# Layer 1 expert mixing: the first partial product moves from the Vector engine to the Scalar engine, with renumbered step counts and a reordered layer 2 finish

A Trainium2 kernel in raw Bass, reviewed for correctness before it was run.

## The reference

~~~python
import numpy as np
import jax
import jax.numpy as jnp
def _softmax(x, axis=-1):
    return jax.nn.softmax(x, axis=axis)
def _gelu(x):
    return jax.nn.gelu(x, approximate=True)
def _silu(x):
    return jax.nn.silu(x)
def _sigmoid(x):
    return jax.nn.sigmoid(x)
def _layernorm(x, axis=-1, eps=1e-05):
    m = jnp.mean(x, axis=axis, keepdims=True)
    v = jnp.var(x, axis=axis, keepdims=True)
    return (x - m) / jnp.sqrt(v + eps)
def _scatter_add(tgt, idx, src, axis=0):
    return tgt.at[idx].add(src)
def _segment_sum(src, seg, n):
    return jax.ops.segment_sum(src, seg, n)
kernel_name = 'mk_cond_resid_d4_seqx_r4_b1aca9'
def setup_inputs(seed: int=0):
    np.random.seed(seed)
    _w = jnp.asarray
    def _rec_inputs():
        import jax
        import jax.numpy as jnp
        _rk = jax.random.key(seed)
        x = 7.22e-05 + 1 * jax.random.normal(jax.random.fold_in(_rk, 1), (64, 64, 256), jnp.float32)
        _lenS = 64 - jax.random.randint(jax.random.fold_in(_rk, 7), (64,), 0, max(1, 64 // 4) + 1, jnp.int32)
        _lenS2 = 64 - jax.random.randint(jax.random.fold_in(_rk, 8), (64,), 0, max(1, 64 // 4) + 1, jnp.int32)
        cond_8 = -0.104238 + 1.01173 * jax.random.normal(jax.random.fold_in(_rk, 11), (64, 8), jnp.float32)
        return (x, cond_8)
    x, cond_8 = _rec_inputs()
    def _L0_cond_setup():
        import jax, jax.numpy as jnp
        import numpy as np
        TOP_K = 2
        NUM_MOE_LAYERS = 12
        def _gemma_mlp(x, gate_w, up_w, down_w):
            g = jnp.einsum('bsh,hi->bsi', x, gate_w)
            u = jnp.einsum('bsh,hi->bsi', x, up_w)
            return jnp.einsum('bsi,ih->bsh', jax.nn.gelu(g, approximate=True) * u, down_w)
        key = jax.random.key(seed)
        ks = jax.random.split(key, 8)
        B, S, H, I, E = (32, 64, 256, 1024, 8)
        std = 0.02
        return {'x': jax.random.normal(ks[0], (B, S, H), jnp.float32), 'router_logits': jax.random.normal(ks[1], (B, E), jnp.float32), 'skill_gate': jax.random.normal(ks[2], (E, H, I), jnp.float32) * std, 'skill_up': jax.random.normal(ks[3], (E, H, I), jnp.float32) * std, 'skill_down': jax.random.normal(ks[4], (E, I, H), jnp.float32) * std, 'shared_gate': jax.random.normal(ks[5], (H, I), jnp.float32) * std, 'shared_up': jax.random.normal(ks[6], (H, I), jnp.float32) * std, 'shared_down': jax.random.normal(ks[7], (I, H), jnp.float32) * std}
    _L0_cond_all = _L0_cond_setup()
    _L0_cond_in = {k: v for k, v in _L0_cond_all.items() if k in ('skill_gate', 'skill_up', 'skill_down', 'shared_gate', 'shared_up', 'shared_down')}
    del _L0_cond_all
    def _L1_cond_setup():
        import jax, jax.numpy as jnp
        import numpy as np
        key = jax.random.key(seed)
        k1, k2, k3, k4, k5 = jax.random.split(key, 5)
        B, N, T, O, G = (32, 64, 256, 256, 8)
        x = jax.random.normal(k1, (B, N, T), dtype=jnp.float32)
        y = jax.random.uniform(k2, (B, G), dtype=jnp.float32)
        weight = jax.random.normal(k3, (G, O, T), dtype=jnp.float32) * (1.0 / np.sqrt(T))
        mask = jax.random.uniform(k4, (O, T), dtype=jnp.float32)
        bias = jax.random.normal(k5, (O,), dtype=jnp.float32)
        return {'x': x, 'y': y, 'weight': weight, 'mask': mask, 'bias': bias}
    _L1_cond_all = _L1_cond_setup()
    _L1_cond_in = {k: v for k, v in _L1_cond_all.items() if k in ('weight', 'mask', 'bias')}
    del _L1_cond_all
    def _L2_cond_setup():
        import jax, jax.numpy as jnp
        import numpy as np
        R = 16
        ALPHA = 32.0
        SCALING = ALPHA / R
        key = jax.random.key(seed)
        ks = jax.random.split(key, 6)
        B, T, C, O, E = (16, 375, 256, 256, 8)
        x = jax.random.normal(ks[0], (B, T, C), dtype=jnp.float32)
        w = jax.random.uniform(ks[1], (B, E), dtype=jnp.float32)
        W_base = jax.random.normal(ks[2], (O, C), dtype=jnp.float32) * 0.02
        b_base = jax.random.normal(ks[3], (O,), dtype=jnp.float32) * 0.02
        As = jax.random.normal(ks[4], (E, R, C), dtype=jnp.float32) * 0.02
        Bs = jax.random.normal(ks[5], (E, O, R), dtype=jnp.float32) * 0.02
        return {'x': x, 'w': w, 'W_base': W_base, 'b_base': b_base, 'As': As, 'Bs': Bs}
    _L2_cond_all = _L2_cond_setup()
    _L2_cond_in = {k: v for k, v in _L2_cond_all.items() if k in ('W_base', 'b_base', 'As', 'Bs')}
    del _L2_cond_all
    def _L3_cond_setup():
        import jax, jax.numpy as jnp
        import numpy as np
        B, S, D = (16, 512, 256)
        E, H = (8, 512)
        key = jax.random.key(seed)
        ks = jax.random.split(key, 8)
        scale = 0.02
        x = jax.random.normal(ks[0], (B, S, D), dtype=jnp.float32)
        opcode_onehot = jax.random.uniform(ks[1], (B, E), dtype=jnp.float32)
        W_up = jax.random.normal(ks[2], (E, H, D), dtype=jnp.float32) * scale
        b_up = jnp.zeros((E, H), dtype=jnp.float32)
        W_gate = jax.random.normal(ks[3], (E, H, D), dtype=jnp.float32) * scale
        b_gate = jnp.zeros((E, H), dtype=jnp.float32)
        W_down = jax.random.normal(ks[4], (E, D, H), dtype=jnp.float32) * scale
        b_down = jnp.zeros((E, D), dtype=jnp.float32)
        return {'x': x, 'opcode_onehot': opcode_onehot, 'W_up': W_up, 'b_up': b_up, 'W_gate': W_gate, 'b_gate': b_gate, 'W_down': W_down, 'b_down': b_down}
    _L3_cond_all = _L3_cond_setup()
    _L3_cond_in = {k: v for k, v in _L3_cond_all.items() if k in ('W_up', 'b_up', 'W_gate', 'b_gate', 'W_down', 'b_down')}
    del _L3_cond_all
    return {'x': x, 'cond_8': cond_8, 'L0_cond_skill_gate': _L0_cond_in['skill_gate'], 'L0_cond_skill_up': _L0_cond_in['skill_up'], 'L0_cond_skill_down': _L0_cond_in['skill_down'], 'L0_cond_shared_gate': _L0_cond_in['shared_gate'], 'L0_cond_shared_up': _L0_cond_in['shared_up'], 'L0_cond_shared_down': _L0_cond_in['shared_down'], 'L1_cond_weight': _L1_cond_in['weight'], 'L1_cond_mask': _L1_cond_in['mask'], 'L1_cond_bias': _L1_cond_in['bias'], 'L2_cond_W_base': _L2_cond_in['W_base'], 'L2_cond_b_base': _L2_cond_in['b_base'], 'L2_cond_As': _L2_cond_in['As'], 'L2_cond_Bs': _L2_cond_in['Bs'], 'L3_cond_W_up': _L3_cond_in['W_up'], 'L3_cond_b_up': _L3_cond_in['b_up'], 'L3_cond_W_gate': _L3_cond_in['W_gate'], 'L3_cond_b_gate': _L3_cond_in['b_gate'], 'L3_cond_W_down': _L3_cond_in['W_down'], 'L3_cond_b_down': _L3_cond_in['b_down']}
def reference(x, cond_8, L0_cond_skill_gate, L0_cond_skill_up, L0_cond_skill_down, L0_cond_shared_gate, L0_cond_shared_up, L0_cond_shared_down, L1_cond_weight, L1_cond_mask, L1_cond_bias, L2_cond_W_base, L2_cond_b_base, L2_cond_As, L2_cond_Bs, L3_cond_W_up, L3_cond_b_up, L3_cond_W_gate, L3_cond_b_gate, L3_cond_W_down, L3_cond_b_down):
    import jax
    import jax.numpy as jnp
    def _L0_cond_ref(x, router_logits, skill_gate, skill_up, skill_down, shared_gate, shared_up, shared_down):
        import jax, jax.numpy as jnp
        import numpy as np
        TOP_K = 2
        NUM_MOE_LAYERS = 12
        def _gemma_mlp(x, gate_w, up_w, down_w):
            g = jnp.einsum('bsh,hi->bsi', x, gate_w)
            u = jnp.einsum('bsh,hi->bsi', x, up_w)
            return jnp.einsum('bsi,ih->bsh', jax.nn.gelu(g, approximate=True) * u, down_w)
        B = x.shape[0]
        E = skill_gate.shape[0]
        rw = jax.nn.softmax(router_logits.astype(jnp.float32), axis=-1)
        w, sel = jax.lax.top_k(rw, TOP_K)
        w = w / w.sum(axis=-1, keepdims=True)
        w = w.astype(x.dtype)
        scale = 1.0 / NUM_MOE_LAYERS
        w = scale * w + (1.0 - scale) * jax.lax.stop_gradient(w)
        dense_w = jnp.zeros((B, E), x.dtype).at[jnp.arange(B)[:, None], sel].add(w)
        def step(acc, params):
            g, u, d, we = params
            return (acc + we[:, None, None] * _gemma_mlp(x, g, u, d), None)
        out, _ = jax.lax.scan(step, jnp.zeros_like(x), (skill_gate, skill_up, skill_down, dense_w.T))
        out = out + _gemma_mlp(x, shared_gate, shared_up, shared_down)
        return out
    def _L1_cond_ref(x, y, weight, mask, bias):
        import jax, jax.numpy as jnp
        import numpy as np
        masked_w = weight * mask[None, :, :]
        w_bot = jnp.einsum('bg,got->bot', y, masked_w)
        return jnp.einsum('bnt,bot->bno', x, w_bot) + bias
    def _L2_cond_ref(x, w, W_base, b_base, As, Bs):
        import jax, jax.numpy as jnp
        import numpy as np
        R = 16
        ALPHA = 32.0
        SCALING = ALPHA / R
        out = jnp.einsum('btc,oc->bto', x, W_base) + b_base
        h = jnp.einsum('btc,erc->bter', x, As)
        lora = jnp.einsum('bter,eor,be->bto', h, Bs, w)
        return out + lora * SCALING
    def _L3_cond_ref(x, opcode_onehot, W_up, b_up, W_gate, b_gate, W_down, b_down):
        import jax, jax.numpy as jnp
        import numpy as np
        B, S, D = (16, 512, 256)
        E, H = (8, 512)
        expert = jnp.argmax(opcode_onehot, axis=-1)
        wu, bu = (W_up[expert], b_up[expert])
        wg, bg = (W_gate[expert], b_gate[expert])
        wd, bd = (W_down[expert], b_down[expert])
        up = jnp.einsum('bsd,bhd->bsh', x, wu) + bu[:, None, :]
        gate = jnp.einsum('bsd,bhd->bsh', x, wg) + bg[:, None, :]
        hidden = jax.nn.silu(up) * gate
        out = jnp.einsum('bsh,bdh->bsd', hidden, wd) + bd[:, None, :]
        return out
    x = x + _L0_cond_ref(x, cond_8, L0_cond_skill_gate, L0_cond_skill_up, L0_cond_skill_down, L0_cond_shared_gate, L0_cond_shared_up, L0_cond_shared_down)
    x = x + _L1_cond_ref(x, cond_8, L1_cond_weight, L1_cond_mask, L1_cond_bias)
    x = x + _L2_cond_ref(x, cond_8, L2_cond_W_base, L2_cond_b_base, L2_cond_As, L2_cond_Bs)
    x = x + _L3_cond_ref(x, cond_8, L3_cond_W_up, L3_cond_b_up, L3_cond_W_gate, L3_cond_b_gate, L3_cond_W_down, L3_cond_b_down)
    return x
_drawn_inputs = setup_inputs
def setup_inputs(seed=0):
    import zlib
    import numpy as np
    out = dict(_drawn_inputs(seed))
    spreads = {'L3_cond_b_up': (0.0, 0.8), 'L3_cond_b_gate': (0.0, 0.8), 'L3_cond_b_down': (0.0, 0.1)}
    factors = {'L2_cond_b_base': 7.118}
    for name, (base, spread) in spreads.items():
        noise = np.random.default_rng([zlib.crc32(name.encode()), seed]).standard_normal(out[name].shape)
        drawn = base * np.exp(spread * noise) if base else spread * noise
        out[name] = jnp.asarray(drawn.astype(out[name].dtype))
    for name, factor in factors.items():
        out[name] = (out[name] * factor).astype(out[name].dtype)
    return out
~~~

## The kernel before

This version passed the check below.

Parts that the change does not touch are left out, as marked.

~~~python
from contextlib import ExitStack
import concourse.bass as bass
from concourse import mybir
F32 = mybir.dt.float32
F32R = mybir.dt.float32r
I32 = mybir.dt.int32
ALU = mybir.AluOpType
ACT = mybir.ActivationFunctionType
AX = mybir.AxisListType
P = 128
NB, S, D = 64, 64, 256
E = 8
DC = D // P
I0, I3 = 1024, 512
R, ALPHA = 16, 32.0
NSH = NB // 2
NR0 = (2 * NB + E) // 2
FIRST = 4
TURNLESS = 2 * (NSH - FIRST)
G0 = NSH + NR0
G3 = (NB + E) // 2
SLOTS0, SLOTS3 = 2 * NR0, 2 * G3
SLOTS = SLOTS0 + SLOTS3
PIECE = 1024
NRAW = 3
# ... lines 26 to 30 left out
NBIAS = 2 * I3 + D
BIASAT = NSH + EXP0 // D
NONE = NB
TOP_SCALE = 1.0 / 12
WARM_UP = 12
DMA_RING = 6144
STEP12 = 12 * E
STEP3 = STEP12 + 10
def build(nc, x, xT, cond, w0, w1, mask, b1, w2, b2, w3, b3, out):
    with ExitStack() as ctx:
        def sb(name, shape, dt=F32):
            return ctx.enter_context(nc.sbuf_tensor(name, shape, dt))
        def sem(name):
            return ctx.enter_context(nc.semaphore(name))
# ... lines 45 to 48 left out
        RS = sb("RS", [P, 4096], F32R)
        FS = sb("FS", [P, 2560])
# ... lines 51 to 55 left out
        weight0 = sb("weight0", [P, NR0])
        Y1 = sb("Y1", [P, NSH, E])
        is3 = sb("is3", [64, G3])
        place = sb("place", [1, SLOTS], I32)
# ... lines 60 to 67 left out
        XSET = [RS[:, at:at + 1024] for at in (0, 3072)]
# ... lines 69 to 80 left out
        x1 = [FS[:, 256:512], FS[:, 512:768]]
        x2 = [FS[:, 768:1024], FS[:, 1024:1280]]
        mixed = FS[:, 1280:1536]
        ranks = FS[:, 1536:1664]
        gathered = [FS[:, 0:256], FS[:, 256:512]]
# ... lines 86 to 103 left out
        bank = [ctx.enter_context(nc.psum_tensor(f"bank{k}", [P, 512], F32)) for k in range(8)]
        gate_ps, up_ps, turn_ps, out_ps = bank[0:2], bank[2:4], bank[4:6], bank[6:8]
        l1_ps, turnx_ps, turn1_ps, l2_ps, turnr_ps = bank[0:4], bank[4], bank[5], bank[6], bank[7]
        up3_ps, gate3_ps, turn3_ps, turnh_ps, out3_ps = bank[0], bank[1], bank[2], bank[3], bank[7]
        first_in = [sem(f"first_in{i}") for i in range(6)]
        first_hi, first_ready = sem("first_hi"), sem("first_ready")
        x_in_acc = sem("x_in_acc")
        cond_in, cond_wide_in = sem("cond_in"), sem("cond_wide_in")
        consts_made, bias_room, bias_in = sem("consts_made"), sem("bias_room"), sem("bias_in")
        zeros_made = sem("zeros_made")
        route_step = sem("route_step")
        route_max, route_exp, route_masks = sem("route_max"), sem("route_exp"), sem("route_masks")
        route_counts, route_slots, route_sums = sem("route_counts"), sem("route_slots"), sem("route_sums")
        route_read = sem("route_read")
        tables_ready = sem("tables_ready")
        raw_in = [sem(f"raw_in{k}") for k in range(NRAW)]
        raw_free = sem("raw_free")
        mask_in, masked = sem("mask_in"), sem("masked")
        split_step = sem("split_step")
        rows_step = sem("rows_step")
        biases_in = sem("biases_in")
        xraw_in = [sem(f"xraw_in{p}") for p in range(2)]
        xh_done, xl_done = sem("xh_done"), sem("xl_done")
        gate_done, up_done = sem("gate_done"), sem("up_done")
        gelu_done, hid_done, turn_done = sem("gelu_done"), sem("hid_done"), sem("turn_done")
        hh_done, hl_done = sem("hh_done"), sem("hl_done")
        down_done, acc_done = sem("down_done"), sem("acc_done")
        cross_done, x1_done, t1_done = sem("cross_done"), sem("x1_done"), sem("t1_done")
        x1h_done, x1l_done = sem("x1h_done"), sem("x1l_done")
        l1_done, mix_step, mix_last = sem("l1_done"), sem("mix_step"), sem("mix_last")
        mix_done = sem("mix_done")
        t2_done, x2h_done, x2l_done = sem("t2_done"), sem("x2h_done"), sem("x2l_done")
        base_done, ranks_done, turnr_done = sem("base_done"), sem("ranks_done"), sem("turnr_done")
        rh_done, rl_done, lora_done = sem("rh_done"), sem("rl_done"), sem("lora_done")
        kept_done = sem("kept_done")
        x3_done, spread_done = sem("x3_done"), sem("spread_done")
        gathered_done, t3_done = sem("gathered_done"), sem("t3_done")
        x3h_done, x3l_done, pick_done = sem("x3h_done"), sem("x3l_done"), sem("pick_done")
        up3_done, gate3_done = sem("up3_done"), sem("gate3_done")
        silu_done, hid3_done, turnh_done = sem("silu_done"), sem("hid3_done"), sem("turnh_done")
        h3h_done, h3l_done = sem("h3h_done"), sem("h3l_done")
        down3_done = sem("down3_done")
        y_done = sem("y_done")
        out_done = [sem(f"out_done{p}") for p in range(2)]
        block = ctx.enter_context(nc.Block())
        @block.sync
        def _(sp):
            def load_x(g, p, shared=False):
                for j in range(2):
                    if shared:
                        b = 2 * g + j
                    else:
                        b = sp.value_load(source0[0:1, bass.ds(2 * (g - NSH) + j, 1)], min_val=0, max_val=NB - 1)
                    dst = xraw[p].rearrange("p (c j s) -> p c j s", c=DC, j=2)[:, :, j, :]
                    sp.dma_start(dst, xT[bass.ds(b, 1)].rearrange("a p c s -> p (a c) s")).then_inc(xraw_in[p], 16)
            def home_x(pair):
                for j in range(2):
                    src = x.rearrange("(t j) s d -> t j s d", j=2)[bass.ds(2 * pair, 2), j]
                    sp.dma_start(acc[S * j:S * (j + 1), bass.ds(2 * pair, 2), :],
                                 src.rearrange("t s d -> s t d")).then_inc(x_in_acc, 16)
            def first_piece(i):
# ... lines 165 to 178 left out
            for j in range(2):
                sp.dma_start(Y1[S * j:S * (j + 1), :, :],
                             cond.rearrange("(t j) e -> j t e", j=2)[j:j + 1].broadcast_to([S, NSH, E]))\
                    .then_inc(cond_wide_in, 16)
# ... lines 183 to 197 left out
            with sp.Fori(0, G3 // 2) as pair:
                for k in range(2):
                    g = 2 * pair + k
                    sp.wait_ge(y_done, g + 1)
                    for j in range(2):
                        b = sp.value_load(dest3[0:1, bass.ds(2 * g + j, 1)], min_val=0, max_val=NB + SLOTS3 - 1)
                        sp.dma_start(out[bass.ds(b, 1)].rearrange("a s d -> (a s) d"),
                                     result[k][S * j:S * (j + 1), :]).then_inc(out_done[k], 16)
            for k in range(2):
                sp.wait_ge(out_done[k], 32 * (G3 // 2))
        @block.gpsimd
        def _(pool):
            def iota(dst, pattern, base, per_partition):
                return pool.iota(dst, pattern=pattern, base=base, channel_multiplier=per_partition,
                                 allow_small_or_imprecise_dtypes=True)
            iota(iota_slot, [[1, SLOTS0]], 0, 0)
# ... lines 214 to 324 left out
        def _(pe):
# ... lines 326 to 350 left out
            SHARED = -1
# ... lines 352 to 374 left out
            def down(g, p, h, e, n2, first=False):
# ... lines 376 to 384 left out
                for c in range(4):
                    wh, wl = weights(at + c * D, D)
                    pe.matmul(ps, chunk(hh[h], c), wh, start=(h == 0 and c == 0), stop=False)
                    pe.matmul(ps, chunk(hh[h], c), wl, start=False, stop=False)
                    mm = pe.matmul(ps, chunk(hl[h], c), wh, start=False, stop=(h == 1 and c == 3))
                mm.then_inc(down_done, 1)
            def quarter_at(q, part):
                within = 2 * D if part == 2 else 2 * P
                return (q // 2) * HALF0 + part * PIECE + (q % 2) * within
            def two_groups(xset, lo_, c):
                t = XSET[xset].rearrange("p (g k n) -> p g k n", g=2, n=P)
                return t[:, :, DC * lo_ + c, :]
            def up_gate_shared(g, xset, q):
                n2 = 2 * g + q
# ... lines 399 to 409 left out
            def down_shared(g, q):
# ... lines 411 to 414 left out
                for p in range(2):
                    for j in range(2):
                        at, tokens = quarter_at(q, 2) + j * D, chunk(hh[q % 2], 2 * j + p)
                        tokens_lo = chunk(hl[q % 2], 2 * j + p)
                        ps = out_ps[p][:, 0:D]
                        pe.matmul(ps, tokens, Wh[:, at:at + D], start=(q == 0 and j == 0), stop=False)
                        pe.matmul(ps, tokens, Wl[:, at:at + D], start=False, stop=False)
                        mm = pe.matmul(ps, tokens_lo, Wh[:, at:at + D], start=False, stop=(q == 3 and j == 1))
                mm.then_inc(down_done, 1)
            def pair_shared(g, xset, first=False):
# ... lines 425 to 438 left out
            def group(g, p, n=3, e=None, before=None, xset=1, after_shared=False):
                e = load_expert(g) if e is None else e
                up_gate(g, p, 0, e, 2 * g, first=n < 1, xset=xset)
                if after_shared:
                    down_shared(g - 2, 2)
                elif n > 0:
                    before = load_expert(g - 1) if before is None else before
                    turn(1, 2 * g - 1, first=n < 2)
# ... lines 447 to 451 left out
                if after_shared:
                    down_shared(g - 2, 3)
                elif n > 0:
                    down(g - 1, 1 - p, 1, before, 2 * g - 1, first=n < 3)
            pe.wait_ge(consts_made, 2)
# ... lines 457 to 465 left out
            with pe.Fori(0, (NSH - FIRST - 4) // 4) as four:
                pair_shared(4 * four + FIRST + 2, 0)
                pair_shared(4 * four + FIRST + 4, 1)
            pair_shared(NSH - 2, 0)
            pe.wait_ge(tables_ready, 1)
            group(NSH, 0, after_shared=True)
            group(NSH + 1, 1)
            with pe.Fori(NSH // 2 + 1, G0 // 2) as pair:
                group(2 * pair, 0)
                group(2 * pair + 1, 1)
            last = load_expert(G0 - 1)
            turn(1, 2 * G0 - 1)
            down(G0 - 1, 1, 0, last, 2 * G0 - 2)
            down(G0 - 1, 1, 1, last, 2 * G0 - 1)
            def turn_x(t, ps):
                for c in range(DC):
                    mm = pe.transpose(chunk(ps, c), chunk(t, c), ident[:, :])
                return mm
            def turn_x1(i, p, first=False):
                pe.wait_ge(x1_done, i + 1)
                if first:
                    pe.wait_ge(hl_done, 2 * G0)
                else:
                    pe.wait_ge(x1l_done, i)
                turn_x(x1[p], turn1_ps).then_inc(t1_done, 1)
            def layer1(i, p, k, first=False):
                if k == 0:
                    pe.wait_ge(x1l_done, i + 1)
                if not first:
                    if k < 3:
                        pe.wait_ge(mix_step, 8 * i + 2 * k - 5)
                    else:
                        pe.wait_ge(mix_done, i)
                at = [L1AT + c * E * D + k * 512 for c in range(DC)]
                product(l1_ps[k][:, :], [(chunk(x1h[p], c), chunk(x1l[p], c), Wh[:, at[c]:at[c] + 512],
                                          Wl[:, at[c]:at[c] + 512]) for c in range(DC)]).then_inc(l1_done, 1)
            def base(i, p, first=False):
                pe.wait_ge(x2l_done, i + 1)
                if not first:
                    pe.wait_ge(x3_done, i)
                n = D + E * R
                at = [L2AT + c * n for c in range(DC)]
                product(l2_ps[:, 0:n], [(chunk(x2h[p], c), chunk(x2l[p], c), Wh[:, at[c]:at[c] + n],
                                         Wl[:, at[c]:at[c] + n]) for c in range(DC)]).then_inc(base_done, 1)
            def turn_ranks(i, first=False):
                pe.wait_ge(ranks_done, i + 1)
                if not first:
                    pe.wait_ge(rl_done, i)
                pe.transpose(turnr_ps[:, 0:P], ranks, ident[:, :]).then_inc(turnr_done, 1)
            def lora(i):
                pe.wait_ge(rl_done, i + 1)
                at = L2AT + 3 * D
                for ah, w in ((rh, Wh), (rh, Wl), (rl, Wh)):
                    mm = pe.matmul(l2_ps[:, 0:D], ah, w[:, at:at + D], start=False, stop=(ah is rl),
                                   skip_group_check=True)
                mm.then_inc(lora_done, 1)
            def turn_x2(i, p, first=False):
                pe.wait_ge(mix_done, i + 1)
                if not first:
                    pe.wait_ge(x2l_done, i)
                turn_x(x2[p], turnx_ps).then_inc(t2_done, 1)
            pe.sem_inc(down3_done, 1)
            turn_x1(0, 0, first=True)
            pe.wait_ge(split_step, STEP3)
            pe.wait_ge(acc_done, G0)
            def step(i, p, before=True, after=True, first=False, second=False):
                layer1(i, p, 0, first=first)
                layer1(i, p, 1, first=first)
                if before and not second:
                    lora(i - 2)
                if before:
                    turn_x2(i - 1, 1 - p, first=second)
                if after:
                    turn_x1(i + 1, 1 - p)
                layer1(i, p, 2, first=first)
                if before:
                    base(i - 1, 1 - p, first=second)
                layer1(i, p, 3, first=first)
                if before:
                    turn_ranks(i - 1, first=second)
            step(0, 0, before=False, first=True)
            step(1, 1, second=True)
            with pe.Fori(1, NSH // 2 - 1) as pair:
                step(2 * pair, 0)
# ... lines 550 to 557 left out
            def turn_x3(i, p, first=False):
                pe.wait_ge(gathered_done, i + 1)
                if first:
                    pe.wait_ge(mix_done, NSH)
                else:
                    pe.wait_ge(x3l_done, i)
                turn_x(gathered[p], turn3_ps).then_inc(t3_done, 1)
            def load_expert3(i):
                return pe.value_load(turn3[0:1, bass.ds(i, 1)], min_val=0, max_val=E - 1)
            def up_gate3(i, p, e, first=False):
                at = (e % 4) * EXP3
# ... lines 569 to 589 left out
            def down3(i, p, e, first=False):
# ... lines 591 to 602 left out
                mm.then_inc(down3_done, 1)
            def step3(i, p, before=True, after=True, after2=True, first=False, second=False):
                if before:
                    e_before = load_expert3(i - 1)
# ... lines 607 to 619 left out
            step3(0, 0, before=False, first=True)
            step3(1, 1, second=True)
            with pe.Fori(1, G3 // 2 - 1) as pair:
                step3(2 * pair, 0)
# ... lines 624 to 628 left out
        def _(act):
# ... lines 630 to 633 left out
            def split_x(g, p, free=None, xset=1):
                act.wait_ge(xraw_in[p], 16 * (g - p) + 32)
                if free is not None:
                    act.wait_ge(up_done, free)
                act.activation(xh[xset][p], xraw[p], ACT.Copy).then_inc(xh_done, 1)
            def gelu(h, n2, first=False):
                act.wait_ge(gate_done, n2 + 1)
# ... lines 641 to 643 left out
            def hidden_hi(h, n2, first=False, skipped=0):
                act.wait_ge(turn_done, n2 + 1 - skipped)
                if not first:
                    act.wait_ge(down_done, n2 - 1)
                act.activation(hh[h], turn_ps[h][:, :], ACT.Copy).then_inc(hh_done, 1)
            def hidden_hi_shared(h, n2):
                act.wait_ge(hid_done, n2 + 1)
                act.wait_ge(down_done, n2 - 1)
                act.activation(hh[h], hid[h], ACT.Copy).then_inc(hh_done, 1)
            def pair_shared(g, xset, first=False, last=False):
                gelu(0, 2 * g)
# ... lines 655 to 663 left out
            def group(g, p, n=3, after=1, skipped=TURNLESS, xset=1, after_shared=False):
                gelu(0, 2 * g, first=n < 1)
                if after_shared:
                    hidden_hi_shared(1, 2 * g - 1)
                elif n > 0:
                    hidden_hi(1, 2 * g - 1, first=n < 2, skipped=skipped)
                if after == 1:
                    split_x(g + 1, 1 - p, free=None if n < 1 else 2 * g, xset=xset)
                elif after == 2:
                    for k in range(2):
                        split_x(g + 1 + k, k)
                gelu(1, 2 * g + 1, first=n < 1)
                hidden_hi(0, 2 * g, first=n < 1, skipped=skipped)
            def first_piece(i):
                act.wait_ge(first_in[i], 16)
                act.activation(Wh[:, i * PIECE:(i + 1) * PIECE], first_raw[i], ACT.Copy).then_inc(first_hi, 1)
            first_piece(0)
            split_x(0, 0, xset=0)
# ... lines 682 to 694 left out
                pair_shared(4 * four + FIRST + 2, 0)
                pair_shared(4 * four + FIRST + 4, 1)
            pair_shared(NSH - 2, 0, last=True)
            group(NSH, 0, after_shared=True)
            group(NSH + 1, 1)
            with act.Fori(NSH // 2 + 1, G0 // 2 - 1) as pair:
                group(2 * pair, 0)
                group(2 * pair + 1, 1)
            group(G0 - 2, 0)
            group(G0 - 1, 1, after=0)
            hidden_hi(1, 2 * G0 - 1, skipped=TURNLESS)
            def hi(arrived, count, dst, src, done, free=None, freed=None):
                act.wait_ge(arrived, count)
                if free is not None:
                    act.wait_ge(free, freed)
                act.activation(dst, src, ACT.Copy).then_inc(done, 1)
            def at_place(t, half, b):
                return t[half, bass.ds(b, 1), :].rearrange("p a d -> p (a d)")
            halves = (slice(0, S), slice(S, P))
            def cross_over(i, first=False):
                if not first:
                    act.wait_ge(x1_done, i)
                for j in range(2):
                    op = act.activation(cross[halves[j], :], at_place(acc, halves[1 - j], NSH + i), ACT.Copy)
                op.then_inc(cross_done, 1)
            def spread(i):
                act.wait_ge(x3_done, i + 1)
                for j in range(2):
                    op = act.activation(at_place(acc, halves[1 - j], NSH + i), at_place(acc, halves[j], i), ACT.Copy)
                op.then_inc(spread_done, 1)
            def step(i, p, before=True, after=True, after2=True, first=False, second=False, third=False):
                if before and not second:
                    hi(turnr_done, i - 1, rh, turnr_ps[:, 0:P], rh_done,
                       *((None, None) if third else (lora_done, i - 2)))
                if after2:
                    cross_over(i + 2)
                if before:
                    hi(t2_done, i, x2h[1 - p], turnx_ps[:, 0:D], x2h_done,
                       *((None, None) if second or third else (base_done, i - 2)))
                if after:
                    hi(t1_done, i + 2, x1h[1 - p], turn1_ps[:, 0:D], x1h_done,
                       *((None, None) if first else (l1_done, 4 * i)))
                if before and not second:
                    spread(i - 2)
            act.wait_ge(acc_done, G0)
            cross_over(0, first=True)
            cross_over(1)
            hi(t1_done, 1, x1h[0], turn1_ps[:, 0:D], x1h_done)
            step(0, 0, before=False, first=True)
            step(1, 1, second=True)
            step(2, 0, third=True)
            step(3, 1)
            with act.Fori(2, NSH // 2 - 1) as pair:
                step(2 * pair, 0)
                step(2 * pair + 1, 1)
            step(NSH - 2, 0, after2=False)
            step(NSH - 1, 1, after=False, after2=False)
            hi(turnr_done, NSH - 1, rh, turnr_ps[:, 0:P], rh_done, lora_done, NSH - 2)
            hi(t2_done, NSH, x2h[1], turnx_ps[:, 0:D], x2h_done, base_done, NSH - 2)
            hi(turnr_done, NSH, rh, turnr_ps[:, 0:P], rh_done, lora_done, NSH - 1)
            spread(NSH - 2)
            spread(NSH - 1)
            def gather(i, p, first=False):
                batches = [act.value_load(place[0:1, bass.ds(SLOTS0 + 2 * i + j, 1)], min_val=0, max_val=NONE)
                           for j in range(2)]
                if first:
# ... lines 761 to 763 left out
                for j, b in enumerate(batches):
                    op = act.activation(gathered[p][halves[j], :], at_place(acc, halves[j], b), ACT.Copy)
                op.then_inc(gathered_done, 1)
            def pick(i, p, first=False):
                if not first:
                    act.wait_ge(down3_done, i)
                act.activation(pick3[:, p, :], is3[:, bass.ds(i, 1)].broadcast_to([64, P]), ACT.Copy)\
                    .then_inc(pick_done, 1)
            def silu(i, first=False):
# ... lines 773 to 775 left out
                act.activation(act3, up3_ps[:, :], ACT.Silu).then_inc(silu_done, 1)
            def step3(i, p, before=True, after=True, after2=True, first=False, second=False):
                if before:
                    hi(turnh_done, i, h3h, turnh_ps[:, :], h3h_done,
                       *((None, None) if second else (down3_done, i)))
                if after2:
                    gather(i + 2, p)
# ... lines 783 to 790 left out
            step3(0, 0, before=False, first=True)
            step3(1, 1, second=True)
            with act.Fori(1, G3 // 2 - 1) as pair:
                step3(2 * pair, 0)
# ... lines 795 to 799 left out
        def _(dve):
# ... lines 801 to 805 left out
            TT, TS, STT = dve.tensor_tensor, dve.tensor_scalar, dve.scalar_tensor_tensor
            eid = small[:, 0:E]
            colb = small[:, 8:9]
            def col(k):
                return small[:, k:k + 1]
            m1, i1, m2, i2, nm1, ssum, w1c, w2c, rc, pos1, pos2, pos3 = (
                col(k) for k in (16, 19, 20, 21, 17, 18, 22, 23, 24, 25, 26, 27))
# ... lines 813 to 817 left out
            def first_of(values, top, index, mask):
                done(TS(junk, values, top, None, ALU.is_ge))
                done(TT(junk, junk, eid, ALU.mult))
                done(dve.tensor_reduce(index, junk, AX.X, ALU.min))
                done(TS(mask, eid, index, None, ALU.is_equal))
            def route_choose():
                dve.wait_ge(cond_in, 16)
                done(dve.tensor_reduce(m1, condt, AX.X, ALU.max))
                TS(nm1, m1, -1.0, None, ALU.mult).then_inc(route_max, 1)
                dve.wait_ge(consts_made, 2)
                first_of(condt, m1, i1, M1)
                done(STT(cond2, M1, -3.0e38, condt, ALU.mult, ALU.add))
                done(dve.tensor_reduce(m2, cond2, AX.X, ALU.max))
                first_of(cond2, m2, i2, M2)
                TT(Mt, M1, M2, ALU.add)
                dve.tensor_copy(M3, M1).then_inc(route_masks, 1)
            def blocks(k):
                return small[:, k:k + 16].rearrange("b (a e) -> b a e", a=2)
            def route_weights():
                dve.wait_ge(route_exp, 1)
# ... lines 838 to 911 left out
            def route_tables():
# ... lines 913 to 916 left out
                for j in range(2):
                    half = slice(S * j, S * (j + 1))
                    dve.tensor_copy(weight0[half, :], turn_ps[0][half, SLOTS + j:SLOTS + SLOTS0:2])
                TS(batch, turn_ps[0][0:1, 0:SLOTS], float(NONE), None, ALU.add).then_inc(route_read, 1)
                dve.wait_ge(route_read, 2)
                TS(source0[:, :], batch[:, 0:SLOTS0], float(NB - 1), None, ALU.min)
# ... lines 923 to 953 left out
            def add_shared(g, p, pairs=False):
                dve.wait_ge(down_done, 2 * (g - p) + 4 if pairs else 2 * g + 2)
                dve.wait_ge(x_in_acc, 16 * (g - p) + 32)
                at = acc[:, bass.ds(g, 1), :].rearrange("p a d -> p (a d)")
                TT(at, out_ps[p][:, 0:D], at, ALU.add).then_inc(acc_done, 1)
            def add_pair(g):
                for p in range(2):
                    add_shared(g + p, p, pairs=True)
            def pair_shared(g, xset, first=False, last=False):
# ... lines 963 to 969 left out
                for q in range(1, 4):
                    hidden(q % 2, 2 * g + q, turned=2 * g if first and q == 1 else None)
                    hidden_lo_shared((q - 1) % 2, 2 * g + q - 1)
                    if q == 1:
# ... lines 974 to 977 left out
            def add(g, p):
                batches = [dve.value_load(place[0:1, bass.ds(2 * (g - NSH) + j, 1)], min_val=0, max_val=NONE)
                           for j in range(2)]
                dve.wait_ge(down_done, 2 * g + 2)
                dve.wait_ge(acc_done, g)
                for j, b in enumerate(batches):
                    half = slice(S * j, S * (j + 1))
                    at = acc[half, bass.ds(b, 1), :].rearrange("p a d -> p (a d)")
                    op = STT(at, out_ps[p][half, 0:D], weight0[half, bass.ds(g - NSH, 1)], at, ALU.mult, ALU.add)
                op.then_inc(acc_done, 1)
            def group(g, p, n=3, after=1, add_before=add, skipped=TURNLESS, xset=1, after_shared=False):
                for h in range(2):
                    hidden(h, 2 * g + h, turned=None if after_shared or n < 1 else 2 * g + h - 1 - skipped)
                    if h == 0:
                        if after_shared:
                            hidden_lo_shared(1, 2 * g - 1)
                        elif n > 0:
                            hidden_lo(1, 2 * g - 1)
                        if after == 1:
                            split_x(g + 1, 1 - p, xset=xset)
                        elif after == 2:
                            for k in range(2):
                                split_x(g + 1 + k, k)
                    else:
                        hidden_lo(0, 2 * g)
                if after_shared:
                    add_pair(g - 2)
                elif n > 0:
                    add_before(g - 1, 1 - p)
            def first_piece(n, i):
# ... lines 1008 to 1032 left out
            route_tables()
            with dve.Fori(1, (NSH - FIRST - 4) // 4) as four:
                pair_shared(4 * four + FIRST + 2, 0)
                pair_shared(4 * four + FIRST + 4, 1)
            pair_shared(NSH - 2, 0, last=True)
            group(NSH, 0, after_shared=True)
            dve.wait_ge(zeros_made, 1)
            group(NSH + 1, 1)
            with dve.Fori(NSH // 2 + 1, G0 // 2 - 1) as pair:
                group(2 * pair, 0)
                group(2 * pair + 1, 1)
            group(G0 - 2, 0)
            group(G0 - 1, 1, after=0)
            hidden_lo(1, 2 * G0 - 1)
            add(G0 - 1, 1)
            def home(i):
                return acc[:, bass.ds(i, 1), :].rearrange("p a d -> p (a d)")
            def join(i, p, first=False):
                dve.wait_ge(cross_done, i + 1)
                if first:
                    dve.wait_ge(acc_done, G0)
                else:
                    dve.wait_ge(t1_done, i - 1)
                TT(x1[p], cross, home(i), ALU.add).then_inc(x1_done, 1)
            def mix_start(i, p, first=False):
                if not first:
                    dve.wait_ge(t2_done, i - 1)
                    dve.wait_ge(kept_done, i - 1)
                TT(x2[p], x1[p], b1s, ALU.add).then_inc(mix_step, 1)
            def mix(i, p, k):
                for q in range(2):
                    y = Y1[:, bass.ds(i, 1), 2 * k + q]
                    ps = l1_ps[k][:, q * D:(q + 1) * D]
                    if k == 0 and q == 0:
                        dve.wait_ge(l1_done, 4 * i + 1)
                        dve.wait_ge(mix_step, 8 * i + 1)
                    if k == 0 and q == 1:
                        TS(mixed, ps, y, None, ALU.mult).then_inc(mix_step, 1)
                        return
                    if q == 0:
                        dve.wait_ge(l1_done, 4 * i + k + 1)
                    if k < 3:
                        sum_ = (x2[p], mixed)[q]
                        if k > 0:
                            dve.wait_ge(mix_step, 8 * i + 2 * k + q)
                        STT(sum_, ps, y, sum_, ALU.mult, ALU.add).then_inc(mix_step, 1)
                    else:
                        if q == 0:
                            dve.wait_ge(mix_step, 8 * i + 8)
                        else:
                            dve.wait_ge(mix_last, i + 1)
                        STT(x2[p], ps, y, x2[p], ALU.mult, ALU.add).then_inc(mix_last if q == 0 else mix_done, 1)
            def mix_sums(i, p):
                dve.wait_ge(mix_step, 8 * i + 7)
                TT(x2[p], x2[p], mixed, ALU.add).then_inc(mix_step, 1)
            def lo(i, dst, src, hi, hi_done, done_):
                dve.wait_ge(hi_done, i)
                TT(dst, src, hi.bitcast(F32), ALU.subtract).then_inc(done_, 1)
            def weigh(i):
                dve.wait_ge(base_done, i + 1)
                if not (isinstance(i, int) and i == 0):
                    dve.wait_ge(turnr_done, i)
                y = Y1[:, bass.ds(i, 1), :].rearrange("p a e -> p (a e)").unsqueeze(2).broadcast_to([P, E, R])
                STT(ranks.rearrange("p (e r) -> p e r", e=E), l2_ps[:, D:D + E * R].rearrange("p (e r) -> p e r", e=E),
                    ALPHA / R, y, ALU.mult, ALU.mult).then_inc(ranks_done, 1)
            def ranks_lo(i):
                lo(i + 1, rl, turnr_ps[:, 0:P], rh, rh_done, rl_done)
            def keep(i, p):
                dve.wait_ge(mix_done, i + 1)
                TT(home(i), x2[p], b2s, ALU.add).then_inc(kept_done, 1)
            def finish2(i):
                dve.wait_ge(lora_done, i + 1)
                dve.wait_ge(kept_done, i + 1)
                TT(home(i), l2_ps[:, 0:D], home(i), ALU.add).then_inc(x3_done, 1)
            def step(i, p, before=True, after=True, after2=True, first=False, second=False):
                if before:
                    keep(i - 1, 1 - p)
                mix_start(i, p, first=first or second)
                if before and not second:
                    ranks_lo(i - 2)
                mix(i, p, 0)
                mix(i, p, 1)
                if before and not second:
                    finish2(i - 2)
                if before:
                    lo(i, x2l[1 - p], turnx_ps[:, 0:D], x2h[1 - p], x2h_done, x2l_done)
                if after:
                    lo(i + 2, x1l[1 - p], turn1_ps[:, 0:D], x1h[1 - p], x1h_done, x1l_done)
                mix(i, p, 2)
                if before:
                    weigh(i - 1)
                mix_sums(i, p)
                if after2:
                    join(i + 2, p)
                mix(i, p, 3)
            dve.wait_ge(cond_wide_in, 32)
            dve.wait_ge(biases_in, 32)
            join(0, 0, first=True)
            join(1, 1, first=True)
            lo(1, x1l[0], turn1_ps[:, 0:D], x1h[0], x1h_done, x1l_done)
            step(0, 0, before=False, first=True)
            step(1, 1, second=True)
            with dve.Fori(1, NSH // 2 - 1) as pair:
                step(2 * pair, 0)
                step(2 * pair + 1, 1)
            step(NSH - 2, 0, after2=False)
            step(NSH - 1, 1, after=False, after2=False)
            keep(NSH - 1, 1)
            ranks_lo(NSH - 2)
            finish2(NSH - 2)
            lo(NSH, x2l[1], turnx_ps[:, 0:D], x2h[1], x2h_done, x2l_done)
            weigh(NSH - 1)
            ranks_lo(NSH - 1)
            finish2(NSH - 1)
            def hidden3(i, first=False):
                dve.wait_ge(silu_done, i + 1)
                dve.wait_ge(gate3_done, i + 1)
                if not first:
                    dve.wait_ge(turnh_done, i)
                TT(hid3, gate3_ps[:, :], act3, ALU.mult).then_inc(hid3_done, 1)
            def finish3(i, p, first=False):
                batches = [dve.value_load(place[0:1, bass.ds(SLOTS0 + 2 * i + j, 1)], min_val=0, max_val=NONE)
                           for j in range(2)]
                dve.wait_ge(down3_done, i + 2)
                if not first:
                    dve.wait_ge(out_done[p], 16 * (i - p))
                for j, b in enumerate(batches):
                    half = slice(S * j, S * (j + 1))
                    op = TT(result[p][half, :], out3_ps[half, 0:D],
                            acc[half, bass.ds(b, 1), :].rearrange("p a d -> p (a d)"), ALU.add)
                op.then_inc(y_done, 1)
            def step3(i, p, before=True, after=True, first=False, early=False):
# ... lines 1165 to 1184 left out
def kernel(x, cond_8, L0_cond_skill_gate, L0_cond_skill_up, L0_cond_skill_down, L0_cond_shared_gate,
# ... lines 1186 to 1191 left out
    def rows(w):
        w = np.asarray(w)
        return np.swapaxes(w.reshape(*w.shape[:-2], w.shape[-2] // P, P, w.shape[-1]), -3, -2)
    x = np.asarray(x)
    gate = rows(np.concatenate([np.asarray(L0_cond_shared_gate)[None], np.asarray(L0_cond_skill_gate)]))
# ... lines 1197 to 1224 left out
    aps = {k: nc.dram_tensor(f"in_{k}", v.shape, mybir.dt.from_np(v.dtype), kind="ExternalInput").ap()
           for k, v in ins.items()}
    out = nc.dram_tensor("out_rows", (NB + SLOTS3, S, D), F32, kind="ExternalOutput").ap()
# ... lines 1228 to 1231 left out
~~~

## The change

The Vector engine is the busiest engine in the layer 1 and layer 2 pipeline, so the multiplication that starts the `mixed` sum becomes a ScalarE `Copy` with a per-partition scale, signalled by a new semaphore `mixed_done`. The Vector chain then has seven `mix_step` increments per group instead of eight, and every wait on that semaphore is renumbered. `finish2` moves behind the two low-part subtractions, so that the TensorEngine receives its operands for the next products earlier.

~~~diff
--- before.py
+++ after.py
@@ -130,8 +130,9 @@
         down_done, acc_done = sem("down_done"), sem("acc_done")
         cross_done, x1_done, t1_done = sem("cross_done"), sem("x1_done"), sem("t1_done")
         x1h_done, x1l_done = sem("x1h_done"), sem("x1l_done")
         l1_done, mix_step, mix_last = sem("l1_done"), sem("mix_step"), sem("mix_last")
+        mixed_done = sem("mixed_done")
         mix_done = sem("mix_done")
         t2_done, x2h_done, x2l_done = sem("t2_done"), sem("x2h_done"), sem("x2l_done")
         base_done, ranks_done, turnr_done = sem("base_done"), sem("ranks_done"), sem("turnr_done")
         rh_done, rl_done, lora_done = sem("rh_done"), sem("rl_done"), sem("lora_done")
@@ -492,9 +493,9 @@
                 if k == 0:
                     pe.wait_ge(x1l_done, i + 1)
                 if not first:
                     if k < 3:
-                        pe.wait_ge(mix_step, 8 * i + 2 * k - 5)
+                        pe.wait_ge(mix_step, 7 * i + 2 * k - 5)
                     else:
                         pe.wait_ge(mix_done, i)
                 at = [L1AT + c * E * D + k * 512 for c in range(DC)]
                 product(l1_ps[k][:, :], [(chunk(x1h[p], c), chunk(x1l[p], c), Wh[:, at[c]:at[c] + 512],
@@ -721,12 +722,19 @@
                 act.wait_ge(x3_done, i + 1)
                 for j in range(2):
                     op = act.activation(at_place(acc, halves[1 - j], NSH + i), at_place(acc, halves[j], i), ACT.Copy)
                 op.then_inc(spread_done, 1)
+            def first_mixed(i, first=False):
+                act.wait_ge(l1_done, 4 * i + 1)
+                if not first:
+                    act.wait_ge(mix_step, 7 * i)
+                act.activation(mixed, l1_ps[0][:, D:2 * D], ACT.Copy, scale=Y1[:, bass.ds(i, 1), 1])\
+                    .then_inc(mixed_done, 1)
             def step(i, p, before=True, after=True, after2=True, first=False, second=False, third=False):
                 if before and not second:
                     hi(turnr_done, i - 1, rh, turnr_ps[:, 0:P], rh_done,
                        *((None, None) if third else (lora_done, i - 2)))
+                first_mixed(i, first=first)
                 if after2:
                     cross_over(i + 2)
                 if before:
                     hi(t2_done, i, x2h[1 - p], turnx_ps[:, 0:D], x2h_done,
@@ -1059,32 +1067,25 @@
                     dve.wait_ge(t2_done, i - 1)
                     dve.wait_ge(kept_done, i - 1)
                 TT(x2[p], x1[p], b1s, ALU.add).then_inc(mix_step, 1)
             def mix(i, p, k):
+                if k == 0:
+                    dve.wait_ge(mixed_done, i + 1)
+                else:
+                    dve.wait_ge(l1_done, 4 * i + k + 1)
                 for q in range(2):
+                    if k == 0 and q == 1:
+                        break
                     y = Y1[:, bass.ds(i, 1), 2 * k + q]
-                    ps = l1_ps[k][:, q * D:(q + 1) * D]
-                    if k == 0 and q == 0:
-                        dve.wait_ge(l1_done, 4 * i + 1)
-                        dve.wait_ge(mix_step, 8 * i + 1)
-                    if k == 0 and q == 1:
-                        TS(mixed, ps, y, None, ALU.mult).then_inc(mix_step, 1)
-                        return
-                    if q == 0:
-                        dve.wait_ge(l1_done, 4 * i + k + 1)
-                    if k < 3:
-                        sum_ = (x2[p], mixed)[q]
-                        if k > 0:
-                            dve.wait_ge(mix_step, 8 * i + 2 * k + q)
-                        STT(sum_, ps, y, sum_, ALU.mult, ALU.add).then_inc(mix_step, 1)
-                    else:
-                        if q == 0:
-                            dve.wait_ge(mix_step, 8 * i + 8)
-                        else:
-                            dve.wait_ge(mix_last, i + 1)
-                        STT(x2[p], ps, y, x2[p], ALU.mult, ALU.add).then_inc(mix_last if q == 0 else mix_done, 1)
+                    sum_ = mixed if k < 3 and q == 1 else x2[p]
+                    if (k, q) == (3, 1):
+                        dve.wait_ge(mix_last, i + 1)
+                    elif (k, q) != (1, 1):
+                        dve.wait_ge(mix_step, 7 * i + {(0, 0): 1, (1, 0): 2, (2, 0): 3, (2, 1): 4, (3, 0): 7}[k, q])
+                    signal = mix_step if k < 3 else (mix_last, mix_done)[q]
+                    STT(sum_, l1_ps[k][:, q * D:(q + 1) * D], y, sum_, ALU.mult, ALU.add).then_inc(signal, 1)
             def mix_sums(i, p):
-                dve.wait_ge(mix_step, 8 * i + 7)
+                dve.wait_ge(mix_step, 7 * i + 6)
                 TT(x2[p], x2[p], mixed, ALU.add).then_inc(mix_step, 1)
             def lo(i, dst, src, hi, hi_done, done_):
                 dve.wait_ge(hi_done, i)
                 TT(dst, src, hi.bitcast(F32), ALU.subtract).then_inc(done_, 1)
@@ -1111,14 +1112,14 @@
                 if before and not second:
                     ranks_lo(i - 2)
                 mix(i, p, 0)
                 mix(i, p, 1)
-                if before and not second:
-                    finish2(i - 2)
                 if before:
                     lo(i, x2l[1 - p], turnx_ps[:, 0:D], x2h[1 - p], x2h_done, x2l_done)
                 if after:
                     lo(i + 2, x1l[1 - p], turn1_ps[:, 0:D], x1h[1 - p], x1h_done, x1l_done)
+                if before and not second:
+                    finish2(i - 2)
                 mix(i, p, 2)
                 if before:
                     weigh(i - 1)
                 mix_sums(i, p)
~~~

## The check

The check is the build for the chip, then a run in the instruction-level simulator with its race detector on. The run must end, and the outputs must be finite and agree with the reference within bounds. The ways it can end:

A. it passes
B. a data race: two accesses to the same memory (SBUF, PSUM or DRAM) that nothing orders, a PSUM bank conflict among them
C. a semaphore race: a wait that different increments can meet, or an increment or clear that is not ordered with a wait and can change what the wait sees
D. deadlock or hang: instructions wait on each other for ever, whether the build finds the cycle, the simulator stops, or the run times out
E. NaN or inf turns up in an output or on the way
F. wrong values: finite, but they differ from the reference by more than the check allows
G. a read of memory that was never written or still holds another tile's data, or an access out of bounds
H. the build refuses the kernel: no space, an operand or instruction that the hardware rules do not allow, or a check of the builder such as low-precision accumulation
I. the chip stops the program with an error

## The review, before the run

**Counts on `mix_step`.** Per group i the increments are:
- `mix_start` gives 7i+1.
- (0,0) gives 7i+2.
- (1,0) and (1,1) give 7i+3 and 7i+4.
- (2,0) and (2,1) give 7i+5 and 7i+6.
- `mix_sums` gives 7i+7.

The (3,q) products signal `mix_last` and `mix_done`. The total is seven, so the base `7 * i` is right.

The waits match. (0,0) waits 7i+1 and (1,0) waits 7i+2. (2,0) waits 7i+3 for the last write of `x2`, and (2,1) waits 7i+4 for the last write of `mixed`. `mix_sums` waits 7i+6, which covers both sums, and (3,0) waits 7i+7. (1,1) has no `mix_step` wait; its input comes from ScalarE, and `mixed_done` was already awaited in `mix(i, p, 0)`. The dictionary has every key it is asked for, since (1,1) and (3,1) branch away. Only DVE increments this semaphore, in program order, as before.

**PSUM bank 0.** ScalarE and VectorE both read `l1_ps[0]` now. By the Trainium skill's PSUM page, two engines reading one bank and quadrant together is a collision even on disjoint columns. `dve.wait_ge(mixed_done, i + 1)` precedes the DVE read, so the two are serial. It also replaces the direct wait on `l1_done`, because ScalarE waited `4 * i + 1` first.

The next PE write waits `7 * i + 2 * k - 5`. For k=0 that is 7(i-1)+2, the DVE read, which follows the ScalarE read. For k=1 it is 7(i-1)+4, and for k=2 it is 7(i-1)+6; each is the bank's last reader. Bank 3 still waits on `mix_done`.

**`mixed`.** ScalarE overwrites it after `act.wait_ge(mix_step, 7 * i)`, the previous `mix_sums`, which is its last reader. Group 0 skips this wait. Its `l1_done` wait leads through PE to the end of layer 0, and ScalarE itself waited `acc_done` for G0. Later reuse of this part of `FS` was ordered behind the DVE's last access, and the ScalarE write precedes that access.

**`Y1` on ScalarE.** ScalarE never waits on `cond_wide_in`. DVE waits on it before `join(0, 0, first=True)`. The chain `x1l_done`, `layer1(0, 0, 0)`, `l1_done` carries that order to ScalarE.

**Deadlock.** `first_mixed(i)` needs `layer1(i, p, 0)`, which needs `x1l_done` and `mix_step` 7i-5 from DVE step i-1. It also needs 7i from that same step. The `rh` copy in front of it needs `turn_ranks(i-2)`, issued in PE step i-1. DVE `mix(i, p, 0)` therefore waits on nothing later than itself. In steps 0 and 1 the `first` and `second` flags leave the same order. The tail calls `first_mixed` for groups 30 and 31, so `mixed_done` reaches 32.

**Moved `finish2`.** It now follows the two `lo` calls, which wait for `x2h_done` i and `x1h_done` i+2. ScalarE issues both copies before `spread(i - 2)`, the consumer of `x3_done`. PE needs `x3_done` only in `base(i - 1)`, after both turns. No cycle appears. `base` still waits for the read of bank 6, and the `lo` buffers are protected by `base_done` and `l1_done` inside the `hi` copies.

**Operands and numerics.** `Y1[:, bass.ds(i, 1), 1]` is the same [P, 1] form that the DVE uses. ScalarE takes a per-partition scale pointer and reads fp32 from PSUM. The product stays fp32, and `Copy` needs no new activation table.

**Least trusted place.** `scale=Y1[:, bass.ds(i, 1), 1]` is a pointer scalar at a register-held address on ScalarE. The shown ScalarE code uses dynamic addresses only for `acc`, `place` and `is3` tensor operands, so builder support is inferred from the DVE use. A second, smaller doubt is a wait in an omitted line that still uses the old multiple of eight. The visible guards of the layer 3 start use `mix_done` and `x3_done`.

A 0.86, B 0.05, C 0.01, D 0.03, E 0.005, F 0.015, G 0.005, H 0.02, I 0.005

Forecast: A

## The result

The version passed the check.

## An earlier try

An earlier version of this change failed with a data race:

~~~text
PsumBankConflict: PSUM bank conflict (core 0): DVE READ(bank0) and the earlier Activation READ(bank0) both use PSUM bank 0, partitions 0-31, and nothing orders them: the earlier instruction is Activation instruction #514 and engine DVE is only synchronized with Activation instructions through #513. Two engines may not access one 2048-byte PSUM bank within the same 32-partition quadrant at the same time, reads included and whether or not their bytes overlap (here partitions 0-127 on Activation and 0-127 on DVE): the bank is one single-ported RAM per partition and the hardware does not arbitrate. On trn2 the NEFF runs to completion and NRT reports TRAINIUM_NC_ERROR_TYPE_PSUM_COLLISION (NRT_EXEC_COMPLETED_WITH_ERR, code 1004), a colliding read can return corrupted data and a colliding Activation or DVE write is mostly dropped; measured for every pairing of a PE write, an Activation read or write and a DVE read or write in one block, clean across quadrants and across banks. Order the two with a semaphore wait, or put them on different banks. (neuron-cc's scheduler fences such pairs, in a pass concourse does not run; Tile serializes the accesses to each PSUM bank.)
[cut]
~~~

From that version to this one:

~~~diff
--- before.py
+++ after.py
@@ -489,20 +489,18 @@
                 else:
                     pe.wait_ge(x1l_done, i)
                 turn_x(x1[p], turn1_ps).then_inc(t1_done, 1)
             def layer1(i, p, k, first=False):
                 if k == 0:
                     pe.wait_ge(x1l_done, i + 1)
                 if not first:
                     if k < 3:
                         pe.wait_ge(mix_step, 7 * i + 2 * k - 5)
-                        if k == 0:
-                            pe.wait_ge(mixed_done, i)
                     else:
                         pe.wait_ge(mix_done, i)
                 at = [L1AT + c * E * D + k * 512 for c in range(DC)]
                 product(l1_ps[k][:, :], [(chunk(x1h[p], c), chunk(x1l[p], c), Wh[:, at[c]:at[c] + 512],
                                           Wl[:, at[c]:at[c] + 512]) for c in range(DC)]).then_inc(l1_done, 1)
             def base(i, p, first=False):
                 pe.wait_ge(x2l_done, i + 1)
                 if not first:
                     pe.wait_ge(x3_done, i)
@@ -1064,29 +1062,30 @@
                 else:
                     dve.wait_ge(t1_done, i - 1)
                 TT(x1[p], cross, home(i), ALU.add).then_inc(x1_done, 1)
             def mix_start(i, p, first=False):
                 if not first:
                     dve.wait_ge(t2_done, i - 1)
                     dve.wait_ge(kept_done, i - 1)
                 TT(x2[p], x1[p], b1s, ALU.add).then_inc(mix_step, 1)
             def mix(i, p, k):
-                dve.wait_ge(l1_done, 4 * i + k + 1)
+                if k == 0:
+                    dve.wait_ge(mixed_done, i + 1)
+                else:
+                    dve.wait_ge(l1_done, 4 * i + k + 1)
                 for q in range(2):
                     if k == 0 and q == 1:
                         break
                     y = Y1[:, bass.ds(i, 1), 2 * k + q]
                     sum_ = mixed if k < 3 and q == 1 else x2[p]
-                    if (k, q) == (1, 1):
-                        dve.wait_ge(mixed_done, i + 1)
-                    elif (k, q) == (3, 1):
+                    if (k, q) == (3, 1):
                         dve.wait_ge(mix_last, i + 1)
-                    else:
+                    elif (k, q) != (1, 1):
                         dve.wait_ge(mix_step, 7 * i + {(0, 0): 1, (1, 0): 2, (2, 0): 3, (2, 1): 4, (3, 0): 7}[k, q])
                     signal = mix_step if k < 3 else (mix_last, mix_done)[q]
                     STT(sum_, l1_ps[k][:, q * D:(q + 1) * D], y, sum_, ALU.mult, ALU.add).then_inc(signal, 1)
             def mix_sums(i, p):
                 dve.wait_ge(mix_step, 7 * i + 6)
                 TT(x2[p], x2[p], mixed, ALU.add).then_inc(mix_step, 1)
             def lo(i, dst, src, hi, hi_done, done_):
                 dve.wait_ge(hi_done, i)
                 TT(dst, src, hi.bitcast(F32), ALU.subtract).then_inc(done_, 1)
~~~

## Which parts matter

Each of these was run through the same check:

- the change without its part at lines 496 to 496 (from `pe.wait_ge(mix_step, 8 * i + 2 * k - 5)`) of the kernel before: deadlocked ("DeadlockException: Deadlock detected! / simulate(): machine quiescent with 17 timeline(s) still parked — deadlock: /   core 0 I-1187: parked on SemWait { wait: SyncWait { sync_type: semaphore, id: 164, ant_name: Some("lora_done"), wait_mode: sem_ge_imm, wait_value: Some(32), wait_reg: None }, receive_overhead_ns: 8 }")
- the change without its part at lines 1063 to 1086 (from `for q in range(2):`) of the kernel before: failed with a data race ("PsumBankConflict: PSUM bank conflict (core 0): DVE READ(bank0) and the earlier Activation READ(bank0) both use PSUM bank 0, partitions 0-31, and nothing orders them: the earlier instruction is Activation instruction #514 and engine DVE is only synchronized with Activation instructions through #513. Two engines may not access one 2048-byte PSUM bank within the same 32-partition quadrant at the same time, reads included and whether or not their bytes overlap (here partitions 0-127 on Activation and 0-127 on DVE): the bank is one single-ported RAM per parti")

## Why

The riskiest place is PSUM bank 0. Before the change only the Vector engine (DVE) read it in layer 1. Now the Scalar engine (ACT) reads columns D to 2D in `first_mixed`, and DVE reads columns 0 to D in the (0,0) product. Both hang on the same `l1_done` count, 4i+1, and different columns do not make the two reads safe.

The line that orders them is `dve.wait_ge(mixed_done, i + 1)` at k == 0. ACT raises `mixed_done` on the reading instruction itself, so the DVE read starts only after that read has completed.

Two runs decide this. The earlier try waited `dve.wait_ge(l1_done, 4 * i + k + 1)` for every k and reached `mixed_done` only at (1,1). It failed with a bank conflict between ACT instruction #514 and a DVE read. Leaving out the part with the new `mix` body restores the old waits on `l1_done` and `mix_step` at (0,0), with none on `mixed_done`, and it fails with the same conflict at #514.

The early wait also makes `l1_done` unnecessary at k == 0, since ACT waits `4 * i + 1` before its read. It covers the input of (1,1), which has no `mix_step` wait of its own.

The second place is PE's reuse of bank 0. `pe.wait_ge(mix_step, 7 * i + 2 * k - 5)` gives 7(i-1)+2 for k = 0. That is the DVE (0,0) read of the previous group, which itself follows the ACT read. The earlier try had a separate `pe.wait_ge(mixed_done, i)` here; the passing version dropped it without a race.

The third place is the factor seven. One group raises `mix_step` once in `mix_start`, five times in `mix` and once in `mix_sums`. Leaving the old `8 * i` in PE's wait deadlocked.

- The count puts the stall at group 6. Layer 0's end does not matter here; only these three engines' counts do.
- `layer1(6, p, 0)` waits 43, which `mix_start` of group 6 meets with 7·6+1.
- DVE then reaches 44 with (0,0) and stops before (1,0) at `dve.wait_ge(l1_done, 4 * i + k + 1)`, needing 26.
- The increment to 26 belongs to `layer1(6, p, 1)`, where PE waits for 45.
- The increment to 45 belongs to (1,0), behind the DVE wait. Each engine waits for the other.

The printed message shows a wait for `lora_done` at 32, the count after all 32 groups. That wait lies downstream; the excerpt names neither its engine nor the PE wait, so the trip above rests on the arithmetic.

The buffer `mixed` is rewritten by ACT after `act.wait_ge(mix_step, 7 * i)`, which is the previous `mix_sums`, its last reader. A wait for 7i+2 instead would deadlock, because that count comes from (0,0), which waits for `mixed_done` (not run).

`finish2(i - 2)` moved behind the two `lo` calls. Those depend on `turn_x2(i - 1, ...)` and `turn_x1(i + 1, ...)`, which PE issues before `base(i - 1, ...)`, so PE is not yet waiting for `x3_done`. Moving it past `weigh(i - 1)` would close a cycle: `weigh` waits for `base_done`, and that `base` waits for the `x3_done` raised by `finish2(i - 2)` (not run).

What the evidence does not settle: no run removed `act.wait_ge(mix_step, 7 * i)` or the `finish2` move, and the renumbered `mix_sums` wait was left out only together with the whole new `mix` body. What each of them does by itself rests on reading. No timing is shown, so any gain is open.

## On a chip

The pass says nothing of speed: the Trainium skill's VectorE page gives ScalarE a larger fixed cost per PSUM-to-SBUF operation than VectorE (172 against 120 cycles), so whether moving the product pays needs a profile on a chip. The skill's PSUM page says the hardware does not arbitrate bank collisions, so the order of the ACT and DVE reads within one group rests on the `mixed_done` wait alone. No chip run of this kernel is shown.

## The review in hindsight

The forecast was right, and the deciding step was the bank 0 paragraph. It noticed that ACT and DVE now read one bank, applied the rule that disjoint columns do not help, and found `dve.wait_ge(mixed_done, i + 1)` ahead of the DVE read. The earlier try failed at exactly that pair.

The count of seven increments, and the check that `7 * i + 2 * k - 5` lands on 7(i-1)+2, 7(i-1)+4 and 7(i-1)+6, is the part that the deadlocked run confirms as necessary.

One step could have said more. For the moved `finish2` it concluded "No cycle appears" after checking the two `lo` calls now ahead of it and the users of `x3_done`, which is enough for this move. It did not name the later limit: `finish2(i - 2)` must stay before `weigh(i - 1)`, since `weigh` waits for a `base` that needs its `x3_done`. The printed order satisfies this, so the conclusion stands. The two doubts it kept, builder support for the pointer scale and a stale multiple in lines left out, were closed by the pass, the second only for a multiple that would make the check fail.

## What to carry to other kernels

When an operation on a PSUM bank moves to another engine, look for a semaphore between that engine and the one that still reads the bank; a shared wait on the producing matmul releases both at once, and two engines' reads of one bank and quadrant at the same time collide even on different columns. When a step leaves a counted chain, recount the increments per trip and renumber every wait on that semaphore, on every engine. A single leftover old multiple can hold for the first few trips and then deadlock, so evaluate the wait at a later trip and not only at the first.
